# A change to a kernel

A Trainium2 kernel in raw Bass. Each change is traced through the code before it is run; then its result is given, and at the end why.

## The kernel

This version passes the check below. Parts that the changes do not touch are left out, as marked.

~~~python
from contextlib import ExitStack
import numpy as np
import concourse.bass as bass
from concourse import mybir
F32 = mybir.dt.float32
F32R = mybir.dt.float32r
I32 = mybir.dt.int32
I16 = mybir.dt.int16
BF16 = mybir.dt.bfloat16
ALU = mybir.AluOpType
ACT = mybir.ActivationFunctionType
AX = mybir.AxisListType
P = 128
# ... lines 14 to 19 left out
PAIR = 2
# ... lines 21 to 24 left out
class Shapes:
    def __init__(self, x, tok_w, wq, patterns, process_w, process_v, output_w):
        self.images, self.chans, self.height, self.width = x.shape
        self.dim, patch_dim = tok_w.shape
        self.patch = 16
        assert patch_dim == self.chans * self.patch ** 2
        self.rows = self.height // self.patch
        self.cols = self.width // self.patch
        self.tokens = self.rows * self.cols
        self.tile = self.tokens // 2
        self.ptok = PAIR * self.tokens
# ... lines 36 to 38 left out
        self.n_in = patterns.shape[0]
        self.in_tiles = self.n_in // P
        self.n_proc, self.d_pv = process_v.shape
        self.n_out = output_w.shape[0]
# ... lines 43 to 45 left out
        assert self.ptok <= 512 and self.tile <= P and self.halves == 2
class Weights:
    def __init__(self, nc, kept, ctx, s):
        def sb(name, shape, dt):
            return ctx.enter_context(nc.sbuf_tensor(name, shape, dt))
# ... lines 51 to 58 left out
class Pixels:
    SLOTS = 6
    QUARTER = 32
    def __init__(self, nc, ctx, s, x):
# ... lines 63 to 66 left out
        assert PAIR * s.rows <= self.QUARTER and s.patch == 4 * P // self.QUARTER
    def slot(self, j, c):
        return j * self.s.chans + c
    def pad(self, eng):
        s, used = self.s, PAIR * self.s.rows
# ... lines 72 to 74 left out
        for g in range(4):
            at = g * self.QUARTER + used
            eng.dma_start(self.raw[at:at + spare].rearrange("p s h i w j -> p (s h i w j)"), some).then_inc(self.pad_in, 16)
    def load(self, sp, p, j, c):
        s, slot = self.s, self.slot(j, c)
        for n in range(PAIR):
            at = p * PAIR + n
            img = self.x[at:at + 1] if isinstance(p, int) else self.x[bass.ds(at, 1)]
            rows = img[:, c].rearrange("n (r h g i) w -> g r (n h) (i w)", h=2, g=4, i=2)
            for g in range(4):
                first = g * self.QUARTER + n * s.rows
                sp.dma_start(self.raw[first:first + s.rows, slot].rearrange("r h i w j -> r h (i w j)"),
                             rows[g]).then_inc(self.raw_in[slot], 16)
def prepare(nc, s, w, loaded_pixels, tok_w, tok_b, pos, mats, patterns):
    with ExitStack() as ctx:
        def sb(name, shape, dt=F32):
            return ctx.enter_context(nc.sbuf_tensor(name, shape, dt))
        def sem(name):
            return ctx.enter_context(nc.semaphore(name))
# ... lines 94 to 99 left out
        tok_in, pat_in, bias_in = sem("tok_in"), sem("pat_in"), sem("bias_in")
        mats_in = [sem(f"{n}_in") for n in "qkvuo"]
        consts = sem("consts_made")
        summed, averaged, centred = sem("rows_summed"), sem("rows_averaged"), sem("weights_centred")
        turned = sem("weights_turned")
        high = sem("weights_high")
        low = sem("weights_low")
# ... lines 107 to 113 left out
        for m in range(5):
            for d in range(s.halves):
                dst = w.wo if m == 4 else w.qkvu
                at = 0 if m == 4 else m * s.dim
                groups.append(("mat", [mat_nat[:, m, e, d * P:(d + 1) * P] for e in range(s.halves)],
                               [t[:, d, at:at + s.dim] for t in dst]))
# ... lines 120 to 125 left out
        def _(sp):
            sp.dma_start(tok_nat[:], tok_w.rearrange("(e p) k -> p e k", p=P)).then_inc(tok_in, 16)
            for m in range(5):
                sp.dma_start(mat_nat[:, m], mats[m].rearrange("(e p) d -> p e d", p=P)).then_inc(mats_in[m], 16)
            for j in range(2):
                for c in range(s.chans):
                    loaded_pixels.load(sp, j, j, c)
            sp.dma_start(pat_nat[:], patterns.rearrange("(t p) d -> p t d", p=P)).then_inc(pat_in, 16)
        @block.scalar
        def _(act):
# ... lines 136 to 139 left out
            for n, (_, src, (hi, _)) in enumerate(groups):
                act.wait_ge(turned, n + 1)
                act.activation(hi, banks[n % 4][:, 0:P * len(src)], ACT.Copy).then_inc(high, 1)
# ... lines 143 to 158 left out
        def _(dve):
# ... lines 160 to 170 left out
            dve.tensor_tensor(w.bias[:], bias_nat[:, 0], bias_nat[:, 1], ALU.add)
            for n, (_, src, (hi, lo)) in enumerate(groups):
# ... lines 173 to 175 left out
        def _(pe):
            pe.wait_ge(consts, 5)
            for n, (kind, src, _) in enumerate(groups):
# ... lines 179 to 189 left out
                for e, piece in enumerate(src):
                    last = pe.transpose(banks[n % 4][:, e * P:(e + 1) * P], piece, w.ident[:])
                last.then_inc(turned, 1)
def tower(nc, s, w, loaded_pixels, h2_dram):
    with ExitStack() as ctx:
        def sb(name, shape, dt=F32):
            return ctx.enter_context(nc.sbuf_tensor(name, shape, dt))
        def sem(name):
            return ctx.enter_context(nc.semaphore(name))
        T, D, T2 = s.tile, s.dim, s.ptok
        HALF_W = s.cols // 2
        CHANS, QUARTER = s.chans, Pixels.QUARTER
        FFN_BANKS = 4
        FFN = s.in_tiles
        HEADS = D // s.head
# ... lines 205 to 209 left out
        h = sb("h", [T, PAIR, 2, D])
        h2 = sb("h2", [T, 2, PAIR, 2, D])
        q_t = sb("q_t", [P, s.halves, T2])
        k = sb("k", [T, PAIR, 2, D])
        v = sb("v", [T, PAIR, 2, D])
        gate = sb("gate", [T, PAIR, 2, D])
        work = sb("work", [T, PAIR, 2, D])
# ... lines 217 to 233 left out
        h2_stored = [sem(f"h2_stored{n}") for n in range(2)]
        tok_done, h_turned = sem("tok_done"), sem("h_turned")
        q_done, kvu_done, kv_done = sem("q_done"), sem("kvu_done"), sem("kv_done")
        heads_done, g_turned, wo_done = sem("heads_done"), sem("g_turned"), sem("wo_done")
        x2_turned, ffn_done = sem("x2_turned"), sem("ffn_done")
        patch_high, h_t_made, h_copied, q_made = sem("patch_high"), sem("h_t_made"), sem("h_copied"), sem("q_made")
        k_made, tanh_made, squares_made = sem("k_made"), sem("tanh_made"), sem("squares_made")
        g_high, x2_high, gelu_done = sem("g_high"), sem("x2_high"), sem("gelu_done")
        pixels_turned, newton_step, scale_made = sem("pixels_turned"), sem("newton_step"), sem("scale_made")
        patch_low, h_low, stats_made, moments_made = sem("patch_low"), sem("h_low"), sem("stats_made"), sem("moments_made")
        v_made, gate_made, kv_masked, head_sq_made = sem("v_made"), sem("gate_made"), sem("kv_masked"), sem("head_sq_made")
        heads_gated, g_made, g_low, h2_made = sem("heads_gated"), sem("g_made"), sem("g_low"), sem("h2_made")
        x2_made, x2_low, sums_kept = sem("x2_made"), sem("x2_low"), sem("sums_kept")
        pool_step, rstd_made, rstd2_made = sem("pool_step"), sem("rstd_made"), sem("rstd2_made")
        def turned_pixels(ks):
            return pixels[:, ks, :, 0:PAIR * s.rows].rearrange("p w (n r) -> p n w r", n=PAIR)
        def patch_part(part, j, ks):
            return part[:, j, ks].rearrange("p (n w r) -> p n w r", n=PAIR, w=s.cols)
        TOK, TURN_H, X2 = (1, 3), (2, 3), (0, 1)
        def tok_cols(img, t):
            at = img * s.tokens + t * T
            return slice(at, at + T)
# ... lines 256 to 258 left out
        waited = {e.engine: sem(f"waited_{n}") for n, e in (("pe", nc.tensor), ("dve", nc.vector), ("pool", nc.gpsimd))}
# ... lines 260 to 263 left out
        for kind, count in (("f", FFN), ("o", CHANS), ("b", s.ksubs)):
            assert [n for what, n in ORDER if what == kind] == list(range(count))
        LAST = s.pairs - 1
        def run_pair(steps, i, j, before=True, after=True, later=True):
# ... lines 268 to 302 left out
        def since(eng, semaphore, value):
            if not isinstance(value, int) or value > 0:
                eng.wait_ge(semaphore, value)
        def apart(eng, semaphore, value, other=None, other_value=0):
            if other is not None:
# ... lines 308 to 311 left out
        def _(sp):
            def load(p, j):
                for c in range(CHANS):
                    sp.wait_ge(pixels_turned, CHANS * (p - 2) + c + 1)
                    loaded_pixels.load(sp, p, j, c)
            def store(i, j):
                p = 2 * i + j
                sp.wait_ge(h2_made, 2 * p + 2)
                for n in range(PAIR):
                    at = p * PAIR + n
                    img = h2_dram[at:at + 1] if isinstance(i, int) else h2_dram[bass.ds(at, 1)]
                    for t in range(2):
                        sp.dma_start(img.rearrange("n (r g w) d -> g w r (n d)", g=2, w=HALF_W)[t],
# ... lines 325 to 327 left out
            with sp.Fori(0, s.quads - 2) as i:
# ... lines 329 to 334 left out
            for j in range(2):
                sp.wait_ge(h2_stored[j], 16 * 2 * PAIR * s.quads)
        @block.tensor
        def _(pe):
# ... lines 339 to 353 left out
            def turn_h(i, j):
                p = 2 * i + j
                pe.wait_ge(h_t_made, 2 * p + 2)
                for img in range(PAIR):
                    since(pe, h2_made, 2 * p - 1 + img)
                    for t in range(2):
                        for m in range(s.halves):
                            last = pe.transpose(gb[2 + img][0:T, t * D + m * P:t * D + (m + 1) * P],
# ... lines 362 to 375 left out
            def kvu_proj(i, j, n):
# ... lines 377 to 383 left out
                at = (1 + mat) * D
                for t in range(2):
                    n = 0
                    for d in range(s.halves):
                        for a, b in passes(*h_ts, *w.qkvu):
                            last = pe.matmul(gb[bank][0:T, t * D:(t + 1) * D], a[:, d, tok_cols(img, t)],
                                             b[:, d, at:at + D], start=n == 0, stop=n == 3 * s.halves - 1)
                            n += 1
                last.then_inc(kvu_done, 1)
            def kv_prod(i, j, _):
# ... lines 394 to 396 left out
                for img in range(PAIR):
                    for m in range(s.halves):
                        at = (img * s.halves + m) * P
                        for t in range(2):
                            last = pe.matmul(gb[1][:, at:at + P], k[:, img, t, m * P:(m + 1) * P],
                                             v[:, img, t, m * P:(m + 1) * P], start=t == 0, stop=t == 1)
                last.then_inc(kv_done, 1)
            def heads(i, j, _):
                p = 2 * i + j
                pe.wait_ge(kv_masked, p + 1)
                for img in range(PAIR):
                    if img == 1:
                        pe.wait_ge(gate_made, 2 * p + 1)
                    for t in range(2):
                        for m in range(s.halves):
                            last = pe.matmul(gb[(2, 0)[img]][0:T, t * D + m * P:t * D + (m + 1) * P],
                                             q_t[:, m, tok_cols(img, t)], kv[:, img, m, :], start=True, stop=True)
                    last.then_inc(heads_done, 1)
            def turn_tokens(p, made, turned, banks, free):
                pe.wait_ge(made, 2 * p + 2)
                for m in range(s.halves):
                    if free is not None:
# ... lines 419 to 424 left out
            def turn_g(i, j, _):
                p = 2 * i + j
                is_last = isinstance(p, int) and p == s.pairs - 1
                turn_tokens(p, g_made, g_turned, TOK, None if is_last else h_t_made)
            def wo(i, j, _):
                p = 2 * i + j
                pe.wait_ge(g_low, 2 * p + 2)
                for img in range(PAIR):
                    for t in range(2):
                        n = 0
                        for d in range(s.halves):
                            for a, b in passes(*g_ts, *w.wo):
                                last = pe.matmul(gb[TURN_H[img]][0:T, t * D:(t + 1) * D], a[:, d, tok_cols(img, t)],
# ... lines 438 to 457 left out
        def _(act):
            def split_pixels(p, j, ks):
# ... lines 460 to 462 left out
                act.activation(patch_part(patch[0], j, ks), turned_pixels(ks), ACT.Copy).then_inc(patch_high, 1)
# ... lines 464 to 471 left out
            def copy_h(i, j):
                p = 2 * i + j
                since(act, h2_made, 2 * p)
                for img in range(PAIR):
                    act.wait_ge(h_turned, 2 * p + img + 1)
                    act.activation(flat(h[:, img]), gb[2 + img][0:T, :], ACT.Copy).then_inc(h_copied, 1)
# ... lines 478 to 483 left out
            def k_relu_or_tanh(i, j, n):
# ... lines 485 to 491 left out
                if mat == 2:
# ... lines 493 to 495 left out
                    for t in range(2):
                        last = act.activation(gate[:, img, t], gb[(0, 3)[img]][0:T, t * D:(t + 1) * D], ACT.Tanh,
                                              scale=rstd_half[:, 2 * img + t:2 * img + t + 1])
                    last.then_inc(tanh_made, 1)
            def squares(i, j, _):
                p = 2 * i + j
                since(act, x2_turned, 2 * p)
                for img in range(PAIR):
                    act.wait_ge(heads_done, 2 * p + img + 1)
                    for t in range(2):
                        last = act.activation(work[:, img, t], gb[(2, 0)[img]][0:T, t * D:(t + 1) * D], ACT.Square,
                                              scale=rstd[:, 0, 2 * img + t:2 * img + t + 1])
                    last.then_inc(squares_made, 1)
            def high(p, turned, used, per, banks, dst, made):
                since(act, used, per * p)
                for m in range(s.halves):
                    act.wait_ge(turned, 2 * p + m + 1)
                    act.activation(dst[:, m], gb[banks[m]][:, 0:T2], ACT.Copy).then_inc(made, 1)
            def gelu(p, par, f):
# ... lines 515 to 517 left out
                for img in range(PAIR):
                    cols = fb[f % FFN_BANKS][:, img * s.tokens:(img + 1) * s.tokens]
                    at = img * FFN + f
                    last = act.activation(cols, cols, ACT.Gelu, accum_out=gelu_sum[:, par, at:at + 1])
# ... lines 522 to 529 left out
        def _(dve):
            def turn_pixels(p, j, c):
                slot = loaded_pixels.slot(j, c)
                if isinstance(p, int) and p == 0 and c == 0:
# ... lines 534 to 536 left out
                dve.wait_ge(raw_in[slot], 16 * 4 * PAIR * (p // 2 + 1) if isinstance(p, int) else 16 * 4 * PAIR // 2 * (p - j + 2))
# ... lines 538 to 565 left out
            def v_or_gate(i, j, n):
                p = 2 * i + j
                img, mat = divmod(n, 3)
                if mat == 1:
# ... lines 570 to 572 left out
                    dve.tensor_tensor(v[:, img], gb[(3, 2)[img]][0:T, :].rearrange("p (t d) -> p t d", t=2),
                                      rstd_sq[:, 2 * img:2 * img + 2].unsqueeze(2).to_broadcast([T, 2, D]),
                                      ALU.mult).then_inc(v_made, 1)
                if mat == 2:
                    dve.wait_ge(tanh_made, 2 * p + img + 1)
                    dve.scalar_tensor_tensor(flat(gate[:, img]), flat(gate[:, img]), 1.0, gb[(0, 3)[img]][0:T, :],
                                             ALU.add, ALU.mult).then_inc(gate_made, 1)
            def mask_kv(i, j, _):
# ... lines 581 to 584 left out
                dve.tensor_tensor(kv[:].rearrange("p i m d -> p (i m) d"),
                                  gb[1][:].rearrange("p (n d) -> p n d", n=n),
                                  w.head_mask[:].unsqueeze(1).to_broadcast([P, n, P]), ALU.mult).then_inc(kv_masked, 1)
            def head_scales(p):
# ... lines 589 to 597 left out
                after(dve.tensor_scalar(y.bitcast(I32), x.bitcast(I32), -0.5, float(0x5F3759DF), ALU.mult, ALU.add))
                for _ in range(3):
                    after(dve.tensor_tensor(xy, x, y, ALU.mult))
                    after(dve.scalar_tensor_tensor(xy, xy, -0.5, y, ALU.mult, ALU.mult))
                    after(dve.scalar_tensor_tensor(y, xy, 1.5, y, ALU.add, ALU.mult))
                by_tile = head_scale[:].rearrange("t i (g h) -> t (i g) h", g=2)
                dve.tensor_tensor(by_tile, by_tile, rstd_sq_half[:].unsqueeze(2).to_broadcast([T, 2 * PAIR, HEADS]),
                                  ALU.mult).then_inc(scale_made, 1)
                assert steps == NEWTON_STEPS
            def norm_and_gate(i, j, _):
# ... lines 608 to 617 left out
                for img in range(PAIR):
                    dve.tensor_tensor(work[:, img].rearrange("p t (h d) -> p (t h) d", d=s.head),
                                      gate[:, img].rearrange("p t (h d) -> p (t h) d", d=s.head),
                                      head_scale[:, img].unsqueeze(2).to_broadcast([T, 2 * HEADS, s.head]),
# ... lines 622 to 627 left out
            def residual(i, j, _):
# ... lines 629 to 631 left out
                for img in range(PAIR):
                    dve.wait_ge(wo_done, 2 * p + img + 1)
                    dve.tensor_tensor(flat(h2[:, j, img]), flat(h[:, img]), gb[TURN_H[img]][0:T, :],
                                      ALU.add).then_inc(h2_made, 1)
# ... lines 636 to 649 left out
            def keep_sums(p, par, _):
                dve.wait_ge(gelu_done, FFN * (p + 1))
                imgs = slice(p * PAIR, (p + 1) * PAIR) if isinstance(p, int) else bass.ds(p * PAIR, PAIR)
# ... lines 653 to 661 left out
        def _(pool):
# ... lines 663 to 665 left out
            def power(p, which, n):
                pool.tensor_scalar(rstd[:, which], moments[:, which, :, 1], LN_EPS, None,
                                   ALU.add).then_inc(pool_step, 1)
# ... lines 669 to 675 left out
                pool.tensor_scalar(rstd_half[:], rstd[:, 0], 0.5, None, ALU.mult)
                pool.tensor_tensor(rstd_sq[:], rstd[:, 0], rstd[:, 0], ALU.mult).then_inc(pool_step, 1)
                apart(pool, pool_step, STEPS * p + 4)
                pool.tensor_scalar(rstd_sq_half[:], rstd_sq[:], 0.5, None, ALU.mult).then_inc(rstd_made, 1)
            def rstd_of_h2(i, j, _):
                p = 2 * i + j
                apart(pool, moments_made, 2 * p + 2, x2_made, 2 * p)
                power(p, 1, 5).then_inc(rstd2_made, 1)
            run_all(pool, {
                "turn_h": rstd_of_h, "wo": rstd_of_h2,
            })
def route(nc, s, w, process_w, process_v, output_w, output_p, search_steps, h2_dram, out):
    with ExitStack() as ctx:
        def sb(name, shape, dt=F32):
            return ctx.enter_context(nc.sbuf_tensor(name, shape, dt))
        def sem(name):
            return ctx.enter_context(nc.semaphore(name))
        B, D = s.images, s.dim
        IN_T, PROC_T, OUT_T = s.in_tiles, s.n_proc // P, s.n_out // P
        assert 2 * B == P and IN_T == OUT_T and s.k_in == s.k_out
        HALF = s.n_in // 2
# ... lines 697 to 703 stand in the diff
        output_nat = sb("output_nat", [P, OUT_T, s.d_pv])
        output_t = sb("output_t", [P, s.n_out])
        out_pat = sb("out_pat", [P, OUT_T, D])
        wide = sb("wide", [P, HALF])
        sure = sb("sure", [P, HALF])
        ties = sb("ties", [P, HALF])
        NARROW = s.n_proc // 2
        narrow = sb("narrow", [P, NARROW])
        left = sb("left", [P, NARROW])
        ranked = sb("ranked", [P, s.k_proc])
        ranked_t = sb("ranked_t", [s.k_proc, P])
        least = sb("least", [P, s.k_proc + 1])
        chosen_t = sb("chosen_t", [P, HALF_T * P])
        word = sb("word", [P, HALF], I16)
# ... lines 718 to 729 stand in the diff
                    return n, g
                g -= home.shape[1]
        peak = sb("peak", [P, 1])
        total = sb("total", [B, 1])
        kth = sb("kth", [P, 1])
# ... lines 735 to 741 stand in the diff
        tried = sb("tried", [P, 5])
        ahead = sb("ahead", [P, 5])
        count = sb("count", [P, 3])
        signs = sb("signs", [P, 1])
        half_width = sb("half_width", [P, 1])
        passed = sb("passed", [P, 3])
        found = sb("found", [P, 1])
        quota = sb("quota", [P, 1])
        n_ties = sb("n_ties", [P, 1])
        n_sure = sb("n_sure", [P, 1])
        turn = [ctx.enter_context(nc.psum_tensor(f"rt{b}", [P, 512], F32)) for b in range(3)]
        sums = ctx.enter_context(nc.psum_tensor("sums", [P, 512], F32))
        prod = [ctx.enter_context(nc.psum_tensor(f"rp{b}", [P, 512], F32)) for b in range(4)]
        process_in = [sem(f"process_in{n}") for n in range(2)]
        small_in, steps_in, masks_made, turned, copied = sem("small_in"), sem("steps_in"), sem("masks_made"), sem("turned"), sem("copied")
        acts_turned, wide_made, chosen = sem("acts_turned"), sem("wide_made"), sem("chosen")
        words_made, tried_made, signs_summed, counted, counted_too = sem("words_made"), sem("tried_made"), sem("signs_summed"), sem("counted"), sem("counted_too")
        summed, ahead_made, judged = sem("summed"), sem("ahead_made"), sem("judged")
        tie_step, ties_counted, ties_placed = sem("tie_step"), sem("ties_counted"), sem("ties_placed")
        taken, softmax = sem("taken"), sem("softmax")
        ranks_found, ranks_turned, ranks_swapped = sem("ranks_found"), sem("ranks_turned"), sem("ranks_swapped")
        chosen_turned, chosen_kept, product, result = sem("chosen_turned"), sem("chosen_kept"), sem("product"), sem("result")
        output_product = sem("output_product")
        h2_in = [sem(f"h2_in{n}") for n in range(3)]
        routed_low = sem("routed_low")
        spread, added, out_stored = sem("spread"), sem("added"), [sem(f"out_stored{n}") for n in range(4)]
        tables = [(r, 4 * c) for r in range(PROC_T) for c in range(IN_T // 4)]
        fills = len(tables)
# ... lines 770 to 775 stand in the diff
            sp.dma_start(steps[:], search_steps).then_inc(steps_in, 16)
            for r in range(2):
                sp.dma_start(process_nat[:, r], process_w[r * P:(r + 1) * P, :]).then_inc(process_in[r], 16)
            for r in range(2, PROC_T):
                sp.wait_ge(turned, (r - 1) * (IN_T // 4))
                sp.dma_start(process_nat[:, r % 2], process_w[r * P:(r + 1) * P, :]).then_inc(process_in[r % 2], 16)
# ... lines 782 to 808 stand in the diff
            pool.wait_ge(masks_made, 1)
            pool.affine_select(out=other_half[:], in_=other_half[:], compare_op=ALU.not_equal, fill=1.0, base=B,
                               pattern=[[-1, P]], channel_multiplier=1).then_inc(masks_made, 1)
            pool.wait_ge(masks_made, 2)
            pool.tensor_tensor(same_image[:], other_half[:], w.ident[:], ALU.add).then_inc(masks_made, 1)
            pool.wait_ge(masks_made, 3)
            pool.affine_select(out=same_image[:], in_=same_image[:], compare_op=ALU.not_equal, fill=1.0, base=-B,
                               pattern=[[-1, P]], channel_multiplier=1).then_inc(masks_made, 1)
            pool.memset(half_width[:], HALF / 2).then_inc(masks_made, 1)
            pool.memset(values[:, :, s.d_pv:], 1.0).then_inc(masks_made, 1)
        @block.tensor
        def _(pe):
            for t in range(HALF_T):
                last = pe.transpose(turn[t // 4][:, (t % 4) * P:(t % 4 + 1) * P], w.acts[:, t * P:(t + 1) * P],
                                    w.ident[:])
                if t % 4 == 3:
                    last.then_inc(acts_turned, 1)
            pe.wait_ge(masks_made, 6)
            def turn_table(f):
                r, first = tables[f]
                pe.wait_ge(process_in[r % 2], 16 * (r // 2 + 1))
                if f >= 4:
                    pe.wait_ge(copied, f - 3)
                for e in range(4):
                    last = pe.transpose(prod[f % 4][:, e * P:(e + 1) * P],
                                        process_nat[:, r % 2, (first + e) * P:(first + e + 1) * P], w.ident[:])
                last.then_inc(turned, 1)
            def sum_halves(n):
                pe.wait_ge(counted, n + 1)
                pe.wait_ge(counted_too, n + 1)
                pe.matmul(sums[:, 0:3], same_image[:], count[:], start=True, stop=True).then_inc(summed, 1)
            def place_ties(stage):
                pe.wait_ge(ties_counted, stage)
                pe.matmul(sums[:, 3:4], other_half[:], n_ties[:], start=True, stop=True)
                pe.matmul(sums[:, 4:5], same_image[:], n_sure[:], start=True, stop=True).then_inc(ties_placed, 1)
            def turn_chosen(src, banks, done):
                for n in range(banks):
                    pe.wait_ge(chosen, done + n + 1)
# ... lines 847 to 861 stand in the diff
                sum_halves(n)
                turn_table(2 * n)
                turn_table(2 * n + 1)
# ... lines 865 to 874 stand in the diff
            for f in range(out_fills):
                for e in range(4):
                    last = pe.transpose(prod[f][:, e * P:(e + 1) * P], output_nat[:, 4 * f + e, :], w.ident[:])
                last.then_inc(turned, 1)
            pe.wait_ge(ranks_found, 1)
            pe.transpose(turn[0][0:s.k_proc, 0:P], ranked[:], w.ident[:]).then_inc(ranks_turned, 1)
            pe.wait_ge(ranks_swapped, 1)
            pe.transpose(turn[1][:, 0:s.k_proc], ranked_t[:], w.ident[0:s.k_proc, 0:s.k_proc]).then_inc(ranks_turned, 1)
# ... lines 883 to 889 stand in the diff
            for n in range(2):
                for u in range(2):
                    at = u * HALF + n * 512
                    last = pe.matmul(prod[n][half_rows(u), :], small_t[:], output_t[:, at:at + 512],
                                     start=True, stop=True)
                last.then_inc(output_product, 1)
            with pe.Fori(0, STAGE // UNROLL) as i:
                for n in range(UNROLL):
                    sum_halves(STAGE + i * UNROLL + n)
            place_ties(3)
            turn_chosen(wide, 2, 3)
            for n in range(HALF_T):
                if n % 4 == 0:
                    pe.wait_ge(chosen_kept, 4 + n // 4 + 1)
                for u in range(2):
                    last = pe.matmul(prod[2][half_rows(u), 0:D], chosen_t[:, n * P + u * B:n * P + (u + 1) * B],
                                     out_pat[:, u * HALF_T + n, :], start=n == 0, stop=n == HALF_T - 1)
# ... lines 907 to 921 stand in the diff
                act.wait_ge(acts_turned, n + 1)
                last = act.activation(wide[:, n * 512:(n + 1) * 512], turn[n][:], ACT.Copy, scale=1.0 / s.tokens)
            last.then_inc(wide_made, 1)
            def count_too(n, search):
                act.wait_ge(tried_made, n + search + 1)
                act.activation(reached_too[:], word[:], ACT.Sign, scale=-1.0, bias=tried[:, 4:5],
                               accum_out=signs[:]).then_inc(signs_summed, 1)
                act.wait_ge(signs_summed, n + 1)
                act.activation(count[:, 2:3], signs[:], ACT.Identity, scale=-0.5,
                               bias=half_width[:]).then_inc(counted_too, 1)
            def copy_table(f):
                r, first = tables[f]
                act.wait_ge(turned, f + 1)
# ... lines 935 to 941 stand in the diff
                    copy_table(2 * n - 2)
                    copy_table(2 * n - 1)
            copy_table(fills - 2)
            copy_table(fills - 1)
            def keep_chosen(banks, done):
                for n in range(banks):
                    act.wait_ge(chosen_turned, done + n + 1)
                    act.activation(chosen_t[:, n * 512:(n + 1) * 512], turn[n][:], ACT.Copy).then_inc(chosen_kept, 1)
            keep_chosen(2, 0)
            act.wait_ge(product, 1)
            act.activation(narrow[:], prod[0][:], ACT.Gelu).then_inc(result, 1)
            for f in range(out_fills):
                act.wait_ge(turned, fills + f + 1)
                act.activation(output_t[:, f * 512:(f + 1) * 512], prod[f][:], ACT.Copy).then_inc(copied, 1)
            act.wait_ge(ranks_turned, 1)
            for u in range(2):
                last = act.activation(ranked_t[:, half_rows(u)], turn[0][0:s.k_proc, half_rows(1 - u)], ACT.Copy)
            last.then_inc(ranks_swapped, 1)
            act.wait_ge(softmax, 1)
            act.activation(left[:], narrow[:], ACT.Exp, bias=peak[:]).then_inc(softmax, 1)
            keep_chosen(1, 2)
            act.wait_ge(softmax, 3)
            act.activation(small[:], prod[2][0:B, 0:s.d_pv], ACT.Copy, scale=total[:]).then_inc(result, 1)
            act.wait_ge(chosen_turned, 4)
            act.activation(small_t[:], turn[1][:, 0:B], ACT.Copy).then_inc(chosen_kept, 1)
            for n in range(2):
                act.wait_ge(output_product, n + 1)
                last = act.activation(wide[:, n * 512:(n + 1) * 512], prod[n][:], ACT.Gelu)
            last.then_inc(wide_made, 1)
            for search in (2, 3):
                with act.Fori(0, ROUNDS // UNROLL) as i:
                    for n in range(UNROLL):
                        count_too(search * ROUNDS + i * UNROLL + n, search)
            keep_chosen(2, 4)
            act.wait_ge(product, 3)
            act.activation(routed[0][:], prod[2][:, 0:D], ACT.Copy).then_inc(result, 2)
        @block.vector
        def _(dve):
            signalled = {}
            def after(semaphore, instruction):
                signalled[semaphore] = signalled.get(semaphore, 0) + 1
                instruction.then_inc(semaphore, 1)
                dve.wait_ge(semaphore, signalled[semaphore])
            def look_through(search):
                dve.tensor_scalar(tried[:], steps[:, 0:5], float(LOWEST), None, ALU.add).then_inc(tried_made, 1)
                dve.wait_ge(tried_made, search * (ROUNDS + 1) + 1)
                def try_three(search, r):
                    n, at = search * ROUNDS + r, 6 * r
                    for m in range(2):
                        last = dve.tensor_scalar(reached[m], word[:], tried[:, 1 + m:2 + m], 0.0, ALU.is_ge, ALU.add,
                                                 accum_out=count[:, m:m + 1])
                    last.then_inc(counted, 1)
                    nxt = slice(at + 6, at + 11) if isinstance(at, int) else bass.ds(at + 6, 5)
                    dve.tensor_scalar(ahead[:], steps[:, nxt], tried[:, 0:1], None, ALU.add).then_inc(ahead_made, 1)
                    dve.wait_ge(summed, n + 1)
                    dve.tensor_scalar(passed[:], sums[:, 0:3], float(s.k_in), 0.0, ALU.is_ge, ALU.add,
                                      accum_out=found[:]).then_inc(judged, 1)
                    dve.wait_ge(ahead_made, n + 1)
                    dve.wait_ge(judged, n + 1)
                    size = slice(at + 5, at + 6) if isinstance(at, int) else bass.ds(at + 5, 1)
                    dve.scalar_tensor_tensor(tried[:], found[:].to_broadcast([P, 5]), steps[:, size], ahead[:],
                                             ALU.mult, ALU.add).then_inc(tried_made, 1)
# ... lines 1004 to 1007 left out
            def count_ties(src, kth, is_tie, number, k):
                places = chosen_t[:, 0:src.shape[1]]
                after(tie_step, dve.tensor_scalar(is_tie, src, kth, 0.0, ALU.is_gt, ALU.add, accum_out=n_sure[:]))
                dve.tensor_scalar(is_tie, src, kth, 0.0, ALU.is_equal, ALU.add,
                                  accum_out=n_ties[:]).then_inc(ties_counted, 1)
                dve.wait_ge(ties_counted, number)
                after(tie_step, dve.tensor_tensor_scan(places, is_tie, is_tie, 0.0, ALU.add, ALU.max))
                dve.wait_ge(ties_placed, number)
                after(tie_step, dve.tensor_scalar(quota[:], sums[:, 4:5], -1.0, float(k), ALU.mult, ALU.add))
                after(tie_step, dve.tensor_tensor(quota[:], quota[:], sums[:, 3:4], ALU.subtract))
            def wide_top_k(stage):
# ... lines 1019 to 1027 left out
                after(tie_step, dve.tensor_tensor(ties[:], sure[:], low_word[:], ALU.add))
# ... lines 1029 to 1031 left out
                after(tie_step, dve.scalar_tensor_tensor(ties[:], chosen_t[:], quota[:], ties[:], ALU.is_le, ALU.add))
                for n in range(2):
                    cols = slice(n * 512, (n + 1) * 512)
# ... lines 1035 to 1043 left out
                    dve.max(eight, src).then_inc(ranks_found, 1)
                else:
                    after(taken, dve.max(eight, src))
                    after(taken, dve.match_replace(out=left[:], in_to_replace=eight, in_values=src, imm_value=NEVER))
                src = left[:]
            k, other = s.k_proc, turn[1]
            dve.wait_ge(ranks_turned, 2)
            after(tie_step, dve.tensor_tensor(peak[:], ranked[:, 0:1], other[:, 0:1], ALU.max))
            dve.tensor_scalar(peak[:], peak[:], -1.0, None, ALU.mult).then_inc(softmax, 1)
            dve.tensor_tensor(least[:, 0:k - 1], ranked[:, 0:k - 1], other[:, 0:k - 1][:, ::-1], ALU.min)
            dve.tensor_copy(least[:, k - 1:k], ranked[:, k - 1:k])
            after(tie_step, dve.tensor_copy(least[:, k:k + 1], other[:, k - 1:k]))
            after(tie_step, dve.reduce_max(kth[:], least[:], axis=AX.X))
            is_tie, kept = ties[:, 0:NARROW], sure[:, 0:NARROW]
            count_ties(narrow[:], kth[:], is_tie, 2, k)
            after(tie_step, dve.scalar_tensor_tensor(kept, chosen_t[:, 0:NARROW], quota[:], is_tie, ALU.is_le, ALU.mult))
            after(tie_step, dve.scalar_tensor_tensor(kept, narrow[:], kth[:], kept, ALU.is_gt, ALU.add))
            dve.wait_ge(softmax, 2)
            dve.tensor_tensor(narrow[:], left[:], kept, ALU.mult).then_inc(chosen, 1)
            dve.wait_ge(product, 2)
            dve.reciprocal(total[:], prod[2][0:B, s.d_pv:s.d_pv + 1]).then_inc(softmax, 1)
# ... lines 1065 to 1078 stand in the diff
    s = Shapes(x, tok_w, wq, patterns, process_w, process_v, output_w)
    h2_dram = nc.dram_tensor("h2_dram", [s.images, s.tokens, s.dim], F32, kind="Internal").ap()
    with ExitStack() as kept:
        with ExitStack() as ctx:
            w = Weights(nc, kept, ctx, s)
            loaded_pixels = Pixels(nc, ctx, s, x)
            prepare(nc, s, w, loaded_pixels, tok_w, tok_b, pos, (wq, wk, wv, wu, wo), patterns)
            tower(nc, s, w, loaded_pixels, h2_dram)
        route(nc, s, w, process_w, process_v, output_w, output_p, search_steps, h2_dram.rearrange("n t d -> (n t) d"),
              out.rearrange("n t d -> (n t) d"))
_INS = ["x", "L0_tok_W", "L0_tok_b", "L0_attn_Wq", "L0_attn_Wk", "L0_attn_Wv", "L0_attn_Wu", "L0_attn_Wo",
        "L0_ffn_input_patterns", "L0_ffn_process_input_weights", "L0_ffn_process_values",
        "L0_ffn_output_input_weights", "L0_ffn_output_patterns"]
def position_table(dim):
    d = dim // 2
    exponent = np.float32(2.0) * np.arange(d, dtype=np.float32) / np.float32(d)
    angle = np.power(10000.0, exponent.astype(np.float64)).astype(np.float32).astype(np.float64)
    return np.stack([np.sin(angle), np.cos(angle)], axis=1).reshape(-1).astype(np.float32)
def search_steps():
    size = 4.0 ** np.arange(KEY_ROUNDS - 1, -1, -1)
    rounds = np.stack([0 * size, size, 2 * size, 3 * size, 3 * size - 0.5, size], axis=1)
    return np.tile(np.append(rounds.reshape(-1), np.zeros(6)), (P, 1)).astype(np.float32)
def kernel(**inputs):
# ... lines 1102 to 1107 left out
    for name in _INS:
        a = _np.ascontiguousarray(inputs[name])
        arrays[f"in_{name}_dram"] = a
        args.append(nc.dram_tensor(f"in_{name}_dram", a.shape, _mybir.dt.from_np(a.dtype), kind="ExternalInput").ap())
    dim = inputs["L0_tok_W"].shape[0]
# ... lines 1113 to 1116 left out
    n, _, height, width = inputs["x"].shape
    shape = (n, (height // 16) * (width // 16), dim)
    args.append(nc.dram_tensor("out_dram", shape, F32, kind="ExternalOutput").ap())
# ... lines 1120 to 1122 left out
~~~

## The check

Each version is built for the chip and then run in the instruction-level simulator with its race detector on. The run must end, and the outputs must be finite and agree with the reference within bounds. A version can fail by a data race, a semaphore race, a deadlock, NaN or inf, wrong values, a read of memory that it has not written, or a refusal by the build. The simulator fills memory that was never written with NaN and refuses most reads of bytes that still belong to an earlier tile.

## Change 1, to the kernel above

~~~diff
--- before.py
+++ after.py
@@ -697,7 +697,6 @@
         HALF_T = IN_T // 2
         ROUNDS = KEY_ROUNDS
         STAGE = 2 * ROUNDS
-        GROUP = 8
         process_nat = sb("process_nat", [P, 2, s.n_in])
         process_t = sb("process_t", [P, IN_T, s.n_proc])
         values = sb("values", [P, PROC_T, s.d_pv + 1])
@@ -718,12 +717,17 @@
         low_word = sb("low_word", [P, HALF], I16)
         reached = [chosen_t[:].bitcast(BF16)[:, n * HALF:(n + 1) * HALF] for n in range(2)]
         reached_too = sb("reached_too", [P, HALF], BF16)
-        EARLY = 3 * GROUP
         UNROLL = 4
-        h2_early = sb("h2_early", [s.tile, EARLY, 2 * D])
-        homes = [h2_early[:], process_nat[0:s.tile].rearrange("p a b -> p (a b)").rearrange("p (n d) -> p n d", d=2 * D),
-                 process_t[0:s.tile].rearrange("p a b -> p (a b)").rearrange("p (n d) -> p n d", d=2 * D)]
-        assert sum(home.shape[1] for home in homes) == B
+        TOKENS = s.tokens // 2
+        CHUNK = 7
+        CHUNKS = TOKENS // CHUNK
+        EARLY = 4
+        h2_early = sb("h2_early", [P, EARLY, CHUNK * D])
+        in_nat = process_nat[:].rearrange("p a b -> p (a b)")[:, 0:2 * CHUNK * D]
+        in_turned = process_t[:].rearrange("p a b -> p (a b)")[:, 0:(CHUNKS - EARLY - 2) * CHUNK * D]
+        homes = [h2_early[:], in_nat.rearrange("p (n y) -> p n y", n=2),
+                 in_turned.rearrange("p (n y) -> p n y", n=CHUNKS - EARLY - 2)]
+        assert CHUNK * CHUNKS == TOKENS and sum(home.shape[1] for home in homes) == CHUNKS
         def h2_home(g):
             for n, home in enumerate(homes):
                 if g < home.shape[1]:
@@ -735,7 +739,7 @@
         small = sb("small", [B, s.d_pv])
         small_t = sb("small_t", [P, B])
         routed = [sb(f"routed_{n}", [P, D], F32R) for n in ("hi", "lo")]
-        both_halves = sb("both_halves", [P, B], F32R)
+        both_halves = sb("both_halves", [P, B, 2], F32R)
         steps = sb("steps", [P, (ROUNDS + 1) * 6])
         same_image = sb("same_image", [P, P])
         other_half = sb("other_half", [P, P])
@@ -770,6 +774,10 @@
         out_fills = OUT_T // 4
         def half_rows(n):
             return slice(n * B, (n + 1) * B)
+        def by_token(ap):
+            return ap.rearrange("p (t d) -> p t d", d=D)
+        def to_all(ap):
+            return ap.unsqueeze(1).to_broadcast([P, CHUNK, D])
         block = ctx.enter_context(nc.Block())
         @block.sync
         def _(sp):
@@ -782,27 +790,21 @@
             sp.dma_start(output_nat[:], output_w.rearrange("(t p) d -> p t d", p=P)).then_inc(small_in, 16)
             sp.dma_start(values[:, :, 0:s.d_pv], process_v.rearrange("(t p) d -> p t d", p=P)).then_inc(small_in, 16)
             sp.dma_start(out_pat[:], output_p.rearrange("(t p) d -> p t d", p=P)).then_inc(small_in, 16)
-            def rows(dram, at, n):
-                first = at * s.tokens
-                where = slice(first, first + n * s.tokens) if isinstance(at, int) else bass.ds(first, n * s.tokens)
-                return dram[where, :].rearrange("(n g t) d -> t (n g) d", t=s.tile, g=2)
-            def tiles(tile, n):
-                return tile.rearrange("t n (g d) -> t (n g) d", g=2)
-            for first in range(0, B, GROUP):
-                n, at = h2_home(first)
+            def rows(dram, g):
+                return dram.rearrange("(p t) d -> p (t d)", t=TOKENS)[:, g * CHUNK * D:(g + 1) * CHUNK * D]
+            for g in range(CHUNKS):
+                n, at = h2_home(g)
                 if at == 0 and n == 1:
                     sp.wait_ge(turned, fills)
                 if at == 0 and n == 2:
                     sp.wait_ge(product, 1)
-                sp.dma_start(tiles(homes[n][:, at:at + GROUP], GROUP), rows(h2_dram, first, GROUP)).then_inc(h2_in[n], 16)
-            STORE = 4
-            for first in range(0, B, STORE):
-                n, at = h2_home(first)
-                sp.wait_ge(added, (first + STORE) // 2)
-                sp.dma_start(rows(out, first, STORE), tiles(homes[n][:, at:at + STORE], STORE)).then_inc(
-                    out_stored[first // STORE % 4], 16)
+                sp.dma_start(homes[n][:, at], rows(h2_dram, g)).then_inc(h2_in[n], 16)
+            for g in range(CHUNKS):
+                n, at = h2_home(g)
+                sp.wait_ge(added, g + 1)
+                sp.dma_start(rows(out, g), homes[n][:, at]).then_inc(out_stored[g % 4], 16)
             for n in range(4):
-                sp.wait_ge(out_stored[n], 16 * (B // STORE // 4))
+                sp.wait_ge(out_stored[n], 16 * len(range(n, CHUNKS, 4)))
         @block.gpsimd
         def _(pool):
             pool.memset(other_half[:], 0.0).then_inc(masks_made, 1)
@@ -847,15 +849,16 @@
                     for t in range(4 * n, 4 * n + 4):
                         last = pe.transpose(turn[n][:, t % 4 * P:(t % 4 + 1) * P], src[:, t * P:(t + 1) * P], w.ident[:])
                     last.then_inc(chosen_turned, 1)
-            def chosen_product(out, tiles, weights, done):
+            def chosen_product(outs, tiles, weights, done):
                 half = tiles // 2
                 order = sorted(range(tiles), key=lambda t: t % half // 4)
                 for n, t in enumerate(order):
                     u, at = divmod(t, half)
-                    if done is not None and n % 8 == 0:
+                    if n % 8 == 0:
                         pe.wait_ge(chosen_kept, done + n // 8 + 1)
-                    last = pe.matmul(out, chosen_t[:, at * P + u * B:at * P + (u + 1) * B], weights(t),
-                                     start=n == 0, stop=n == tiles - 1)
+                    for v, out in enumerate(outs):
+                        last = pe.matmul(out, chosen_t[:, at * P + u * B:at * P + (u + 1) * B], weights(t, v),
+                                         start=n == 0, stop=n == tiles - 1)
                 return last
             assert fills == 2 * STAGE
             for n in range(STAGE):
@@ -865,10 +868,8 @@
             place_ties(1)
             pe.wait_ge(copied, fills)
             turn_chosen(wide, 2, 0)
-            for u in range(2):
-                last = chosen_product(prod[0][half_rows(u), :], IN_T,
-                                      lambda t: process_t[:, t, u * NARROW:(u + 1) * NARROW], 0 if u == 0 else None)
-            last.then_inc(product, 1)
+            chosen_product([prod[0][half_rows(v), :] for v in range(2)], IN_T,
+                           lambda t, v: process_t[:, t, v * NARROW:(v + 1) * NARROW], 0).then_inc(product, 1)
             pe.wait_ge(small_in, 48)
             pe.wait_ge(result, 1)
             assert out_fills == 4
@@ -883,7 +884,7 @@
             place_ties(2)
             turn_chosen(narrow, 1, 2)
             pe.wait_ge(copied, fills + out_fills)
-            chosen_product(prod[2][0:B, 0:s.d_pv + 1], PROC_T, lambda t: values[:, t, :], 2).then_inc(product, 1)
+            chosen_product([prod[2][0:B, 0:s.d_pv + 1]], PROC_T, lambda t, v: values[:, t, :], 2).then_inc(product, 1)
             pe.wait_ge(result, 2)
             pe.transpose(turn[1][:, 0:B], small[:], w.ident[0:B, 0:B]).then_inc(chosen_turned, 1)
             pe.wait_ge(chosen_kept, 4)
@@ -907,15 +908,10 @@
             last.then_inc(product, 1)
             pe.wait_ge(result, 4)
             pe.wait_ge(routed_low, 1)
-            for f in range(B // 2):
-                if f >= 4:
-                    pe.wait_ge(added, f - 3)
-                for g in range(2 * f, 2 * f + 2):
-                    one = both_halves[:, g:g + 1].to_broadcast([P, s.tile])
-                    for n, part in enumerate(routed):
-                        last = pe.matmul(prod[f % 4][0:s.tile, g % 2 * D:(g % 2 + 1) * D], one, part[:],
-                                         start=n == 0, stop=n == 1)
-                last.then_inc(spread, 1)
+            for n, part in enumerate(routed):
+                last = pe.matmul(prod[0][:, 0:D], both_halves[:].rearrange("p b u -> p (b u)"), part[:],
+                                 start=n == 0, stop=n == 1)
+            last.then_inc(spread, 1)
         @block.scalar
         def _(act):
             for n in range(2):
@@ -935,7 +931,7 @@
                 act.activation(process_t[:, first:first + 4, r * P:(r + 1) * P],
                                prod[f % 4][:].rearrange("p (e j) -> p e j", e=4), ACT.Copy).then_inc(copied, 1)
             act.wait_ge(masks_made, 6)
-            act.activation(both_halves[:], same_image[:, 0:B], ACT.Copy)
+            act.activation(both_halves[:], same_image[:, 0:B].unsqueeze(2).to_broadcast([P, B, 2]), ACT.Copy)
             for n in range(STAGE):
                 count_too(n, n // ROUNDS)
                 if n >= 1:
@@ -1065,14 +1061,11 @@
             wide_top_k(2)
             dve.wait_ge(result, 4)
             dve.tensor_tensor(routed[1][:], prod[2][:, 0:D], view(routed[0][:]), ALU.subtract).then_inc(routed_low, 1)
-            for f in range(B // 2):
-                n, at = h2_home(2 * f)
-                if at == 0:
-                    dve.wait_ge(h2_in[n], 16 * (homes[n].shape[1] // GROUP))
-                tiles = homes[n][:, at:at + 2].rearrange("t g (u d) -> t g u d", u=2)
-                dve.wait_ge(spread, f + 1)
-                vectors = prod[f % 4][0:s.tile, :].rearrange("t (g d) -> t g d", g=2)
-                dve.tensor_tensor(tiles, tiles, vectors.unsqueeze(2).to_broadcast([s.tile, 2, 2, D]),
+            dve.wait_ge(spread, 1)
+            for g in range(CHUNKS):
+                n, at = h2_home(g)
+                dve.wait_ge(h2_in[n], 16 * homes[n].shape[1])
+                dve.tensor_tensor(by_token(homes[n][:, at]), by_token(homes[n][:, at]), to_all(prod[0][:, 0:D]),
                                   ALU.add).then_inc(added, 1)
 def vit_tower_kernel(nc, x, tok_w, tok_b, wq, wk, wv, wu, wo, patterns, process_w, process_v,
                      output_w, output_p, pos, search_steps, out):
~~~

### Trace

1. The hunks in order.
 - `GROUP` is dropped.
 - `h2_early` becomes `[P, EARLY, CHUNK * D]`, and `homes` is re-cut over `process_nat` and `process_t` in chunks.
 - `both_halves` becomes `[P, B, 2]`.
 - `by_token` and `to_all` are added.
 - The SP loads and stores go per chunk, using `h2_in`, `added` and `out_stored`.
 - `chosen_product` takes a list of outputs; both halves of `prod[0]` are interleaved and signal `product`.
 - The call on `prod[2]` is adapted to the list.
 - The PE spread loop becomes one two-matmul group into `prod[0]`, with one `spread`.
 - The ACT fill of `both_halves` changes shape.
 - The DVE final add runs per chunk.

2. Sizes. `assert 2 * B == P` gives B = 64. `halves == 2` gives D = 256. `wide` is filled in two pieces of 512, so HALF = 1024, n_in = 2048 and IN_T = 16. Thus `process_nat` has 4096 words per partition. The old assert, 24 + 4096/512 + 16·n_proc/512 = 64, gives n_proc = 1024, PROC_T = 8 and fills = 32. Padding exists (`spare`), and `PAIR * s.rows <= 32`, so 14 rows and columns fit: 196 tokens, TOKENS = 98. The input shape itself is not printed. With 98, CHUNKS = 14 and 7·14 = 98.

3. Do the homes fit their buffers? One chunk is 7·256 = 1792 words. `in_nat` takes 3584 of 4096. `in_turned` has 14 − 4 − 2 = 8 chunks, 14336 of 16384. 4 + 2 + 8 = 14, so the assert holds. `h2_early` shrinks from 24·512·4 = 49152 bytes to 4·1792·4 = 28672, and `both_halves` grows by 256 bytes. Space falls overall.

4. Does the new DRAM view agree with images? `"(p t) d -> p (t d)"` with t = 98 over 64·196 = 12544 rows gives 128 partitions. Partition p holds image p // 2, half p % 2. Chunk g takes tokens 7g to 7g+6 of that half; chunk 13 ends at 98·256. The store uses the same view, so positions return unchanged. Both DMA sides are `[128, 1792]`, contiguous along the last dimension.

5. Is the overlay of old data guarded? Loads g = 0..3 go to the fresh `h2_early`. At g = 4, `at == 0 and n == 1` waits `turned >= 32`, after all table transposes have read `process_nat`. At g = 6, n = 2 waits `product >= 1`, after the first product has read `process_t`. Chunks 5 and 7..13 follow on the same sequencer. The first-product inc is now on the matmul returned by `chosen_product`, the v = 1 matmul of the last tile. The Trainium skill's TensorE page says matmuls start and end in program order, so the v = 0 reads are covered too.

6. Does interleaving two groups in `prod[0]` damage the accumulation? At n = 0, v = 0 starts on partitions 0–63, and v = 1 starts on 64–127. The second start could clear the first's bits. The skill's PSUM page sets the cleared region as the bank times the quadrants written: quadrants 2 and 3 only for v = 1. Quadrants 0 and 1 keep their bits, and later matmuls add. Both use all 128 rows, so they are not different row tiles.

7. Are the chosen tiles ready? For 16 tiles the order is 0–3, 8–11, then 4–7, 12–15. At n = 0 the wait is `chosen_kept >= 1`, at n = 8 it is `>= 2`. Tiles with `at` 0..3 lie in the first 512 columns of `chosen_t`, 4..7 in the second. For PROC_T = 8 only n = 0 waits, for 3. The weights lambdas take `(t, v)` in both calls. `copied >= fills` precedes the first product and orders both `process_t` contents and the old use of `prod[0]`.

8. Who writes `both_halves` and is its layout right? ACT writes `same_image[:, b]` twice into `[:, b, 0:2]`, after `masks_made >= 6`. The step-0 input dimension is a later dimension, not the partition. Flattened column p = 2b + u carries image b, matching step 4. `same_image[k, b]` is 1 at k = b and k = b + 64, so the matmul adds both partial halves of `routed` for image b. PE reads after `result >= 4`, made by a later ACT instruction on a FIFO engine. Increments of `result`: 1, 1, then 2. No missing write here.

9. Is the final matmul legal and free of its bank? F32R operands, 128 stationary columns, 256 moving columns: 1024 bytes in one bank. `prod[0]` was last read by the ACT Gelu into `wide`, earlier on ACT than the `result` of 4. `routed[1]` is covered by `routed_low >= 1`. hi starts the group and lo ends it; `spread` rides on lo. Nothing on PE writes `prod[0]` afterwards, so dropping the `added` wait leaves no overwrite.

10. DVE final loop. `spread >= 1` comes first. g = 0 waits `h2_in[0] >= 64`, g = 4 waits `h2_in[1] >= 32`, g = 6 waits `h2_in[2] >= 128`, each equal to 16 times the home's whole DMA count. A partial count cannot satisfy them, although several DMAs share a semaphore. The operands are `[128, 7, 256]`: one SBUF input, one PSUM input with step 0, output in place with identical addressing. One PSUM tensor input is allowed.

11. Stores. Chunk g waits `added >= g + 1`; g = 13 waits 14, the total. `out_stored` counts are 4, 4, 3, 3 DMAs, with final waits 64, 64, 48, 48. DVE never touches a chunk again after its add. SP blocking at `product >= 1` holds up nothing else, since `small_in` transfers are issued before it. No cycle appears.

12. Leftover names: no printed line still uses `GROUP`, `tiles`, or `STORE`. Lines 1004–1007 and 1019–1043 are left out and not judged.

13. The riskiest new access is the interleaved start of the second half in `prod[0]`; `prod[0][half_rows(v), :]` puts it in separate quadrants. The reuse of `process_t` is closed by `sp.wait_ge(product, 1)`. The unprinted token count remains the small doubt. The forecast is that the version passes.

Verdict before the run: it passes the check (chance of passing: 89 in 100).

### Result

The version passed the check. It also gave the right result on a Trainium2 chip.

## Why change 1 passed

A near version failed with a data race:

~~~text
PsumBankConflict: PSUM bank conflict (core 0): DVE READ(rp0) and the earlier Activation READ(rp0) both use PSUM bank 4, partitions 0-31, and nothing orders them: the earlier instruction is Activation instruction #2068 and engine DVE is only synchronized with Activation instructions through #2067.
Prior Instruction I-5499 : ACT Activation wait:S[spread]>=1 out=[dt.float32@vectors_set:[[256, 128], [1, 256]]] in=[dt.float32@rp0_set:[[512, 128], [1, 256]], 0, 1, 0] func=ActivationFunctionType.Copy  update:S[vectors_kept]++1
[cut]
~~~

From that version to this one (the hunks that bear on the fault; 5 others are left out):

~~~diff
--- before.py
+++ after.py
@@ -985,6 +972,4 @@
             act.wait_ge(product, 3)
             act.activation(routed[0][:], prod[2][:, 0:D], ACT.Copy).then_inc(result, 2)
-            act.wait_ge(spread, 1)
-            act.activation(vectors[:], prod[0][:, 0:D], ACT.Copy).then_inc(vectors_kept, 1)
         @block.vector
         def _(dve):
@@ -1078,5 +1063,5 @@
             dve.tensor_tensor(routed[1][:], prod[2][:, 0:D], view(routed[0][:]), ALU.subtract).then_inc(routed_low, 1)
             dve.wait_ge(spread, 1)
-            for g in BY_VECTOR:
+            for g in range(CHUNKS):
                 n, at = h2_home(g)
                 dve.wait_ge(h2_in[n], 16 * homes[n].shape[1])
~~~

The most fragile place is the end of `route`. One accumulation group fills `prod[0]`, a single `spread` increment announces it, and all `CHUNKS` chunk adds read that same bank.

In this version DVE alone takes it up: `dve.wait_ge(spread, 1)` stands before the loop, and every add uses `to_all(prod[0][:, 0:D])`. The last printed ACT access to `prod[0]`, the Gelu into `wide`, precedes `act.activation(routed[0][:], ...)` with its `result` increment on ACT, and PE waits `result >= 4` before the spreading matmuls. No printed PE line writes the bank afterwards.

The near version added `act.wait_ge(spread, 1)` and a Copy of `prod[0][:, 0:D]` into `vectors`. That released ACT and DVE on the same increment. The message names I-5499, that Copy, against a DVE read of `rp0`, with DVE synchronized only through Activation #2067 while the Copy is #2068. The Copy's `vectors_kept` increment did not order DVE, whose printed wait is on `spread`.

The deciding rule is in the message and on the Trainium skill's PSUM page: two engines may not be in one bank and quadrant together, reads against reads included. Removing ACT's copy leaves one reader.

The trace in hindsight. The forecast was right. Steps 9 and 10 decided it: `prod[0]` is free before the matmuls and DVE waits for `spread`. Step 9 tests earlier ACT use and later PE writes, but never asks whether another engine reads the bank beside DVE, the very fault of the near version; the printed ACT stream ends at the `result` increment of 2, so none does.

Step 12 is false: "no printed line still uses `GROUP`, `tiles`, or `STORE`". `chosen_product(outs, tiles, weights, done)` uses `tiles`, as its parameter. Its range of left-out lines is also too wide: four lines between 1019 and 1043 are printed, 1028 and 1032 to 1034.

Step 2's 196 tokens was an inference from unprinted shapes. The build accepting `CHUNK * CHUNKS == TOKENS` and the correct output settle the layout doubts of steps 3 and 4.

To carry over. When the final reads of a PSUM bank are redistributed among engines, check that two engines released by the same semaphore do not both read it: read against read is a conflict too.
